# A change to a kernel

A Trainium2 kernel in raw Bass for eight cores. Each change is traced through the code before it is run; then its result is given, and at the end why.

## The inputs

The reference program's inputs, by name, type and shape, before any split over the cores:

~~~text
x: float32 [32, 100, 256]
ctx_1024: float32 [32, 361, 256]
mask_BxS2_if1: int32 [32, 361]
g_xattn: float32 [2]
g_ffn: float32 [2]
L0_xattn_Wq: float32 [256, 256]
L0_xattn_bq: float32 [256]
L0_xattn_Wk: float32 [256, 256]
L0_xattn_bk: float32 [256]
L0_xattn_Wv: float32 [256, 256]
L0_xattn_bv: float32 [256]
L0_xattn_Wo: float32 [256, 256]
L0_xattn_bo: float32 [256]
L0_ffn_w_gate: float32 [768, 256]
L0_ffn_w_up: float32 [768, 256]
L0_ffn_w_down: float32 [256, 768]
L1_xattn_wq: float32 [256, 256]
L1_xattn_wk: float32 [256, 256]
L1_xattn_wv: float32 [256, 256]
L1_xattn_wo: float32 [256, 256]
L1_xattn_rel_bias: float32 [32, 16]
L1_ffn_weight: float32 [256, 256]
~~~

## The kernel

This version passes the check below. Parts that the changes do not touch are left out, as marked.

~~~python
from contextlib import ExitStack, contextmanager
import concourse.bass as bass
from concourse import mybir
F32 = mybir.dt.float32
BF16 = mybir.dt.bfloat16
F32R = mybir.dt.float32r
I32 = mybir.dt.int32
I16 = mybir.dt.int16
U16 = mybir.dt.uint16
ALU = mybir.AluOpType
ACT = mybir.ActivationFunctionType
AX_X = mybir.AxisListType.X
CORES = 8
B, T, D = 32, 100, 256
OWN = B // CORES
# ... lines 16 to 18 left out
C = D // 128
# ... lines 20 to 22 left out
G = 4
NG = B // G
GT = G * T
KC = 121
NKC = 3
PARTS = 3
# ... lines 29 to 65 left out
def stage_setup0(nc, ap, dram, keep, x_first, c_first):
    with ExitStack() as ctx:
        sb = lambda n, s, d=F32: ctx.enter_context(nc.sbuf_tensor(n, s, d))
# ... lines 69 to 92 left out
        with nc.Block() as block:
# ... lines 94 to 115 left out
            def _(dve):
# ... lines 117 to 121 left out
                for n, w in enumerate(raw):
                    dve.wait_ge(high_ready, n + 1)
                    dve.scalar_tensor_tensor(out=keep[w][1][:, :, :], in0=raw[w][:, :, :],
                                             scalar=DK ** -0.5 if w == "wq" else 1.0, in1=keep[w][0][:, :, :],
                                             op0=ALU.mult, op1=ALU.subtract).then_inc(built, 1)
# ... lines 127 to 130 left out
            def _(pool):
                nc.gpsimd.memset(keep["neg_half"][:, :], -0.5).then_inc(built, 1)
# ... lines 133 to 153 left out
def quantise_weights(pool, w4, k, scaled, chain):
# ... lines 155 to 165 left out
    elif step == 1:
        done = pool.tensor_scalar(q, q, ROUND, ROUND, ALU.add, ALU.subtract)
# ... lines 168 to 172 left out
def stage_attn0(nc, ap, dram, keep, w4, ffw, w_gate, xnT, x_first, c_first, c_parts):
# ... lines 174 to 189 left out
    with ExitStack() as ctx:
        sb = lambda n, s, d=F32: ctx.enter_context(nc.sbuf_tensor("b_" + n, s, d))
# ... lines 192 to 198 left out
        st0, mv0, ve0, rstd0 = sb("st0", [T, G, 6]), sb("mv0", [T, G, 2]), sb("ve0", [T, G]), sb("rstd0", [T, G])
# ... lines 200 to 202 left out
        kp, qp = ring("kp", 2, [128, PARTS, C, GT], BF16), ring("qp", 2, [128, PARTS, C, GT], BF16)
# ... lines 204 to 223 left out
        (piece_mm, hi_ready, rest_ready, mid_ready, lo_ready, v_ready, turned, stats0, aggr0, var_eps0, rstd0_ready, xn0_ready,
         w_loaded, ones) = [sem(n) for n in (
             "piece_mm", "hi", "rest", "mid", "lo", "v", "turned", "stats0", "aggr0", "var_eps0", "rstd0", "xn0", "w_loaded",
# ... lines 227 to 275 left out
        with nc.Block() as block:
            @block.sync
            def _(sp):
# ... lines 279 to 313 left out
                def piece(j):
# ... lines 315 to 334 left out
                    if i == K1 + 1 and g > 0:
                        sp.wait_ge(lo_ready, 2 * g)
                        store_parts("q0", qp, g - 1, q_stored)
# ... lines 338 to 551 left out
            def _(act):
# ... lines 553 to 561 left out
                def normalise(g):
                    act.wait_ge(rstd0_ready, g + 1)
                    wait_from_one(act, piece_mm, PIECES * (g - 1) + X1 + 1)
                    for b in range(G):
                        nc.scalar.activation(xn0[:, b, :], x[g % XSLOTS][:, b, :], ACT.Identity, bias=off0[:, b:b + 1],
                                             scale=rstd0[:, b:b + 1]).then_inc(xn0_ready, 1)
                def piece(j):
                    g, i = divmod(j, PIECES)
                    if i == K0 and 0 < g <= NG:
                        middle(g - 1, qp, qrest, 1)
# ... lines 572 to 596 left out
                    elif i in (Q0, Q1):
                        high(j, qp, i - Q0, "bq", q_stored)
# ... lines 599 to 661 left out
            def _(dve):
                def c_below(g):
                    dve.wait_ge(c_high, g + 1)
                    dve.tensor_tensor(c_parts[1], c[g % 2][:, :, :, :].rearrange("p c b n -> p c (b n)"), c_parts[0],
                                      ALU.subtract).then_inc(c_low, 1)
# ... lines 667 to 674 left out
                def below(j, parts, m, bias, rest, n):
# ... lines 676 to 678 left out
                    dve.scalar_tensor_tensor(out=rest[:, m, :], in0=bank(j)[:, 0:GT], scalar=keep[bias][:, m:m + 1],
                                             in1=parts[g % 2][:, 0, m, :], op0=ALU.add, op1=ALU.subtract)\
                        .then_inc(rest_ready, 1)
                def normalise(g, i):
# ... lines 683 to 687 left out
                    elif i == 2:
                        dve.wait_ge(stats0, G * (g + 1))
                        wait_from_one(dve, xn0_ready, G * g)
                        wait_from_one(dve, rstd0_ready, g)
# ... lines 692 to 694 left out
                        dve.tensor_scalar(ve0[:, :], mv0[:, :, 1], EPS, None, ALU.add).then_inc(var_eps0, 1)
                def piece(j):
                    if j >= OWN_FIRST:
                        n, i = divmod(j - OWN_FIRST, OWN_PIECES)
                        if i in (OK0, OK1):
                            dve.wait_ge(hi_ready, 4 * NG + 2 * n + i - OK0 + 1)
                            dve.wait_ge(lo_ready, 2 * NG + n)
                            dve.tensor_tensor(krest[:, i - OK0, 0:S], bank(j)[:, 0:S], kp[n % 2][:, 0, i - OK0, 0:S],
                                              ALU.subtract).then_inc(rest_ready, 1)
# ... lines 704 to 713 left out
                    if i in (K0, K1):
                        below(j, kp, i - K0, "bk", krest, 0)
# ... lines 716 to 725 left out
                    elif i in (X0, X1):
                        dve.wait_ge(turned, sum(BY_ACT(n) for n in range(j + 1)))
                        dve.tensor_tensor(xT[1][:, i - X0, :], bank(j)[:, 0:GT], xT[0][:, i - X0, :], ALU.subtract)\
                            .then_inc(x_low, 1)
                    elif i in (Q0, Q1):
                        below(j, qp, i - Q0, "bq", qrest, 1)
# ... lines 732 to 740 left out
                def greatest(t, h):
# ... lines 742 to 751 left out
                    dve.scalar_tensor_tensor(out=minus[:, STACK + HALF:ROWS], in0=top, scalar=-1.0,
                                             in1=minus[:, STACK:STACK + HALF], op0=ALU.mult, op1=ALU.subtract).then_inc(minus_ready, 1)
# ... lines 754 to 760 left out
                for t in range(B + 2):
# ... lines 762 to 797 left out
                    if tail:
                        dve.wait_ge(onT_ready, t)
                        wait_from_one(dve, xnT_ready, t - 1)
                        dve.tensor_tensor(onT[1][:, :, :], M_[:, 0:C * T].rearrange("p (c n) -> p c n", c=C), onT[0][:, :, :],
                                          ALU.subtract).then_inc(onT_low, 1)
# ... lines 803 to 808 left out
                    if t == B - 1:
                        dve.wait_ge(w_high, 1)
                        dve.tensor_tensor(w_gate[1][:, :], ffw["w_gate"][:, :], w_gate[0][:, :], ALU.subtract)\
                            .then_inc(w_low, 1)
            @block.gpsimd
            def _(pool):
                def turn_variance(g):
                    pool.wait_ge(var_eps0, g + 1)
                    wait_from_one(pool, xn0_ready, G * g)
                    pool.tensor_tensor(rstd0[:, :], ve0[:, :], keep["neg_half"][0:T, 0:G], ALU.pow).then_inc(pow0, 1)
                    pool.wait_ge(pow0, g + 1)
                    pool.tensor_tensor(off0[:, :], mv0[:, :, 0], rstd0[:, :], ALU.mult).then_inc(times0, 1)
                    pool.wait_ge(times0, g + 1)
                    pool.tensor_scalar(off0[:, :], off0[:, :], -1.0, None, ALU.mult).then_inc(rstd0_ready, 1)
# ... lines 823 to 830 left out
                def lowest(g, parts, rest, n):
                    pool.wait_ge(mid_ready, 2 * g + n + 1)
                    pool.tensor_tensor(parts[g % 2][:, 2, :, :], rest[:, :, :], parts[g % 2][:, 1, :, :], ALU.subtract)\
                        .then_inc(lo_ready, 1)
                def piece(j):
                    g, i = divmod(j, PIECES)
                    if j >= OWN_FIRST and (j - OWN_FIRST) % OWN_PIECES == OV1:
                        n = (j - OWN_FIRST) // OWN_PIECES
                        pool.wait_ge(mid_ready, 2 * NG + n + 1)
                        pool.tensor_tensor(kp[n % 2][:, 2, :, 0:S], krest[:, :, 0:S], kp[n % 2][:, 1, :, 0:S], ALU.subtract)\
                            .then_inc(lo_ready, 1)
                    if i == K1 and 0 < g <= NG:
                        lowest(g - 1, qp, qrest, 1)
# ... lines 844 to 854 left out
                for t in range(B + 2):
                    if t > 1:
                        pool.wait_ge(var_eps, t - 1)
                        wait_from_one(pool, xn_ready, t - 2)
                        pool.tensor_tensor(rstd[:, :], ve[:, :], keep["neg_half"][0:T, 0:1], ALU.pow).then_inc(pow1, 1)
# ... lines 860 to 875 left out
def stage_ffn(nc, ap, dram, keep, ffw, w_gate, xnT, up, gate, o_own, sc, late, early, early_loaded):
    with ExitStack() as ctx:
        sb = lambda n, s, d=F32: ctx.enter_context(nc.sbuf_tensor("c_" + n, s, d))
# ... lines 879 to 911 left out
        turn = lambda k: k % 3
        size_by_act = lambda k: k % 3 == 0
        with nc.Block() as block:
            @block.sync
            def _(sp):
# ... lines 917 to 920 left out
                sp.dma_start(early["wf"], ap["wf"].rearrange("(c p) n -> p c n", p=128)).then_inc(early_loaded["wf"], 16)
# ... lines 922 to 929 left out
            def _(pool):
                def split_again(t):
# ... lines 932 to 934 left out
                    pool.tensor_tensor(xq[t % 2][1][:, :, :], x(t), xq[t % 2][0][:, :, :], ALU.subtract).then_inc(xq_again, 1)
# ... lines 936 to 940 left out
                pool.tensor_tensor(w_gate[1][:, :], ffw["w_down"][:, :], w_gate[0][:, :], ALU.subtract).then_inc(down_low, 1)
                pool.wait_ge(both_scaled, 1)
                for k in range(CH):
                    if turn(k) == BY_POOL:
# ... lines 945 to 971 left out
            def _(act):
# ... lines 973 to 1010 left out
                for k in range(CH):
                    wait_from_one(act, o_ready, k - RING + 1)
                    nc.scalar.activation(go[k % RING], chunk(gate, k), ACT.Copy, scale=sc["inv"][:, 3:4]).then_inc(go_ready, 1)
                    if turn(k) == BY_ACT:
                        nc.scalar.activation(uo[k % RING], chunk(up, k), ACT.Copy, scale=sc["inv"][:, 2:3]).then_inc(uo_act, 1)
            @block.vector
            def _(dve):
# ... lines 1018 to 1033 left out
                def integers(t):
# ... lines 1035 to 1043 left out
                    dve.tensor_scalar(rows, rows, ROUND, None, ALU.subtract).then_inc(xi_ready, 1)
                def low(t):
                    dve.wait_ge(x_high, t + 1)
                    dve.tensor_tensor(xq[t % 2][1][:, :, :], x(group(0, t)), xq[t % 2][0][:, :, :], ALU.subtract)\
# ... lines 1048 to 1078 left out
                for t in range(NG):
# ... lines 1080 to 1083 left out
                    if t == 1:
                        dve.wait_ge(w_high, 1)
                        dve.tensor_tensor(w_up[1][:, :], ffw["w_up"][:, :], w_up[0][:, :], ALU.subtract).then_inc(w_low, 1)
# ... lines 1087 to 1114 left out
                for k in range(CH):
                    wait_from_one(dve, o_ready, k - RING + 1)
                    if turn(k) == BY_DVE:
                        dve.tensor_scalar(uo[k % RING], chunk(up, k), sc["inv"][:, 2:3], None, ALU.mult).then_inc(uo_dve, 1)
                    dve.wait_ge((uo_dve, uo_pool, uo_act)[turn(k)], k // 3 + 1)
# ... lines 1120 to 1131 left out
def stage_own(nc, ap, out, dram, keep, ffw, w_down, o_own, sc, early, early_loaded, stored):
# ... lines 1133 to 1135 left out
    with ExitStack() as ctx:
        sb = lambda n, s, d=F32: ctx.enter_context(nc.sbuf_tensor("h_" + n, s, d))
# ... lines 1138 to 1143 left out
        wq, wf, x1, bias, below = early["wq"], early["wf"], early["x1"], early["bias"], place("w_gate", 0)
        w1 = {"wo1": place("w_up", 0), "sign": sb("sign", [128, C, D])}
# ... lines 1146 to 1161 left out
        st0, mv0, ve0, rstd0 = sb("st0", [T, 1, 6]), sb("mv0", [T, 1, 2]), sb("ve0", [T, 1]), sb("rstd0", [T, 1])
        q32, qp = sb("q32", [128, C, T]), slots("qp", [128, PARTS, C, T], BF16)
# ... lines 1164 to 1168 left out
        x1_loaded, w_loaded, wf_loaded, bias_loaded = [early_loaded[n] for n in ("x1", "wq", "wf", "bias")]
        (wo_loaded, above, signed, o_ready0, oq_high, oq_ready,
         w_high, w_low, y_mm0, x2_ready, stats0, aggr0, var_eps0, rstd0_ready, rows_ready, rowsT_mm, r_high, r_ready, q_mm,
         q32_ready, q_hi, q_rest, q_mid, q_lo) = [sem(n) for n in (
             "wo_loaded", "above", "signed",
             "o0", "oq_high", "oq", "w_high", "w_low", "y_mm0", "x2", "stats0", "aggr0", "var_eps0", "rstd0", "rows", "rowsT_mm",
             "r_high", "r", "q_mm", "q32", "q_hi", "q_rest", "q_mid", "q_lo")]
# ... lines 1176 to 1186 left out
            return rest * t + (sum(n not in ON_PE for n in range(i)) if i >= 0 else
                               -sum(n not in ON_PE for n in range(2 * NP + i, 2 * NP)))
        QUARTER = H // 4
        def select(copy, u, part, done):
            heads = slice(QUARTER * part, QUARTER * (part + 1))
            copy(ks[u][STACK:ROWS, heads, :], keep["select"][STACK:ROWS, heads].rearrange("p (h n) -> p h n", n=1)
                 .to_broadcast([2 * HALF, QUARTER, S])).then_inc(done, 1)
        def back(u, k, n):
            return (u - n) % SLOTS, k + (u - n) // SLOTS
        with nc.Block() as block:
            @block.sync
            def _(sp):
                def load_v(t):
                    sp.dma_start(va[t][:, 0:2, :, :].rearrange("p a h d -> p a (h d)"),
                                 dram["v1"][t, 0:2 * KC, :].rearrange("(a p) n -> p a n", p=KC)).then_inc(v_loaded[t], 16)
                    sp.dma_start(va[t][0:S - 2 * KC, 2, :, :].rearrange("p h d -> p (h d)"),
                                 dram["v1"][t, 2 * KC:S, :]).then_inc(v_loaded[t], 16)
                load_stack(sp, ks[0], dram["k1"], K_ORDER, 0, loaded[0])
                sp.dma_start(w1["wo1"][:, :, :], ap["wo1"].rearrange("(c p) n -> p c n", p=128)).then_inc(wo_loaded, 16)
                load_v(0)
                load_stack(sp, ks[1], dram["k1"], K_ORDER, 1, loaded[1])
                def store_q(t):
                    sp.wait_ge(q_lo, t + 1)
                    sp.dma_start(dram["q1"][t].rearrange("a (m p) n -> p a m n", p=128), qp[t][:, :, :, :])\
                        .then_inc(q_stored[t], 16)
                def load_q(t):
                    sp.wait_ge(q_stored[t], 16)
                    load_stack(sp, qs[t], dram["q1"], Q_ORDER, t, loaded[t])
                store_q(0)
                store_q(1)
                load_q(0)
                load_q(1)
                for t in range(2, OWN):
                    store_q(t)
                    load_q(t)
                    load_stack(sp, ks[t], dram["k1"], K_ORDER, t, loaded[t])
                    load_v(t - 1)
                load_v(OWN - 1)
                for t in range(OWN):
                    sp.wait_ge(x4_ready, t + 1)
                    sp.dma_start(out[t, :, :], x4[t][:, :]).then_inc(stored[t], 16)
                for t in range(OWN):
                    sp.wait_ge(stored[t], 16)
            @block.tensor
            def _(pe):
                def down(t):
                    pe.wait_ge(oq_ready, t + 1)
                    wait_from_one(pe, x2_ready, t - 1)
                    split_product(nc, Y[t % 2], [lambda c, a=a: oq[t % 2][a][:, c, :] for a in range(2)],
                                  [lambda c, a=a: w_down[a][:, c * D:(c + 1) * D] for a in range(2)], FC).then_inc(y_mm0, 1)
                def turn(t):
                    pe.wait_ge(rows_ready, t + 1)
                    wait_from_one(pe, r_ready, t - 1)
                    for c in range(C):
                        last = transpose(nc, XT[t % 2][:, c, :], rows[:, c * 128:(c + 1) * 128], keep["ident"][0:T, 0:T])
                    last.then_inc(rowsT_mm, 1)
                def queries(t):
                    pe.wait_ge(w_low, 1)
                    pe.wait_ge(r_ready, t + 1)
                    wait_from_one(pe, q32_ready, t)
                    for m in range(C):
                        last = split_product(
# ... lines 1249 to 1261 stand in the diff
                        pe.wait_ge(loaded[u], 16 * NSTACK * (k + 1))
                    wait_from_one(pe, top_ready, n - 1)
                    nc.tensor.matmul(SC[j % 2][:, 0:S], qs[u][0:STACK, HALF * h + j, :], ks[u][0:STACK, HALF * h + j, :],
                                     start=True, stop=True).then_inc(s_mm, 1)
                def turn_minus(t, h):
                    pe.wait_ge(minus_ready, 2 * t + h + 1)
                    nc.tensor.matmul(OP[0:ROWS, 4 * T:5 * T], minus[:, :], keep["ones_ident"][0:T, :],
                                     start=True, stop=True, skip_group_check=True)\
                        .then_inc(m_mm, 1)
                def shifted(t, u, h, i):
                    n = 2 * NP * t + NP * h + i
                    if i == 0:
                        pe.wait_ge(m_ready, 2 * t + h + 1)
                    pair = NP * h + i
                    if (pair - 2) % (2 * NP) in ON_PE:
                        wait_from_one(pe, p_ready, n - 1)
                    else:
                        wait_from_one(pe, added, pairs_added(t, pair - 1))
                    for a in range(2):
                        head = HALF * h + 2 * i + a
                        if pair in ON_PE:
                            pe.wait_ge(bias_low, ON_PE.index(pair) + 1)
                            for low, part in enumerate(bias2):
                                nc.tensor.matmul(ST[i % 2][0:KC, a, 0:NKC * T], ident_r[:, :],
                                                 part[:, 2 * ON_PE.index(pair) + a, :], start=not low, stop=False,
                                                 skip_group_check=True)
                        for c in range(NKC):
                            rows = min(KC, S - c * KC)
                            last = nc.tensor.matmul(ST[i % 2][0:rows, a, c * T:(c + 1) * T],
                                                    ks[u][:, head, c * KC:c * KC + rows], qs[u][:, head, :],
                                                    start=pair not in ON_PE, stop=True, skip_group_check=True)
                    last.then_inc(st_mm, 1)
                def weighted_v(t, u, k, g, minus_read):
                    pe.wait_ge(m_ready, minus_read)
                    pe.wait_ge(p_ready, 2 * NP * t + 2 * g + 2)
                    if g == 0:
                        pe.wait_ge(v_loaded[u], 2 * 16 * (k + 1))
                        wait_from_one(pe, o_ready, t)
                    for c in range(NKC):
                        rows = min(KC, S - c * KC)
                        for j in range(4):
                            last = nc.tensor.matmul(OP[32 * j:32 * j + DV, g * T:(g + 1) * T],
                                                    va[u][0:rows, c, 4 * g + j, :],
                                                    p[(2 * g + j // 2) % NP][0:rows, j % 2, c * T:(c + 1) * T],
                                                    start=(c == 0), stop=(c == NKC - 1), tile_position=(0, 32 * j),
                                                    skip_group_check=True)
                    last.then_inc(pv_mm, 1)
                def turn_o(t):
                    pe.wait_ge(o_ready, t + 1)
                    wait_from_one(pe, x4_ready, t)
                    for g in range(4):
                        last = transpose(nc, M_[0:T, g * 128:(g + 1) * 128], o_sb[:, g * T:(g + 1) * T],
                                         keep["ident"][:, :])
                    last.then_inc(oT_mm, 1)
                def turn_rows(src, ready, t, done):
                    pe.wait_ge(ready, t + 1)
                    for c in range(C):
                        last = transpose(nc, M_[:, c * T:(c + 1) * T], src[:, c * 128:(c + 1) * 128],
                                         keep["ident"][0:T, 0:T])
                    last.then_inc(done, 1)
                def product(lhs, ready, w, t, done):
                    pe.wait_ge(ready, t + 1)
# ... lines 1324 to 1326 left out
                def step(t, u, k, main=True, ahead=True, tail=True, behind=True):
                    after = (t + 1, (u + 1) % SLOTS, k + (u + 1) // SLOTS)
                    for i in range(2 * NP):
# ... lines 1330 to 1340 left out
                        elif main and ahead:
                            if t == 0:
                                pe.wait_ge(selected1, 4)
                            else:
                                pe.wait_ge(selected, 4 if t == 1 else 6)
                            if t == SLOTS - 2:
                                pe.wait_ge(selected3, 2)
                            shifted(*after[0:2], 0, 0)
                        if i == 0 and behind:
                            pe.wait_ge(signed, 1)
                            product(xnT, xnT_ready, w1["sign"], t - 2, f_mm)
                        if i == 1 and tail:
                            weighted_v(t - 1, *back(u, k, 1), 3, 2 * t + (1 if main else 0))
                        if i == 3 and main:
                            weighted_v(t, u, k, 0, 2 * t + 2)
                        if i == 3 and tail:
                            turn_rows(on, on_ready, t - 1, onT_mm)
                        if i == 4 and tail:
                            pe.wait_ge(wo_loaded, 16)
                            product(onT, onT_ready, w1["wo1"], t - 1, y_mm)
                        if i == 5 and main:
                            weighted_v(t, u, k, 1, 2 * t + 2)
                            if ahead:
                                turn_minus(t + 1, 0)
                        if i == 7 and main:
                            weighted_v(t, u, k, 2, 2 * t + (3 if ahead else 2))
                        if i == 7 and tail:
                            turn_rows(xn, xn_ready, t - 1, xnT_mm)
                for j in range(HALF):
                    scores(0, 0, 0, 0, j)
                pe.wait_ge(zeroed, 4)
                turn_minus(0, 0)
                for j in range(HALF):
                    scores(0, 0, 0, 1, j)
                pe.wait_ge(selected0, 4)
                shifted(0, 0, 0, 0)
                for t in range(4):
                    step(t, t, 0, ahead=t < OWN - 1, tail=t > 0, behind=t > 1)
                for t in range(4, OWN + 2):
                    step(t, t % SLOTS, t // SLOTS, main=t < OWN, ahead=t < OWN - 1, tail=t <= OWN)
            @block.scalar
            def _(act):
                def quantise(t):
                    wait_from_one(act, oq_ready, t - 1)
                    nc.scalar.activation(o[t % 2][:, :, :], o_own[:, :, T * t:T * (t + 1)], ACT.Copy, scale=sc["inv"][:, 4:5])\
                        .then_inc(o_ready0, 1)
                    act.wait_ge(o_ready0, t + 1)
                    wait_from_one(act, y_mm0, t - 1)
                    nc.scalar.copy(oq[t % 2][0][:, :, :], o[t % 2][:, :, :]).then_inc(oq_high, 1)
                def rows_high(t):
                    act.wait_ge(rowsT_mm, t + 1)
                    wait_from_one(act, q_mm, t - 1)
                    nc.scalar.copy(r[t % 2][0][:, :, :], XT[t % 2]).then_inc(r_high, 1)
                def query_parts(t):
                    act.wait_ge(q_mm, t + 1)
                    wait_from_one(act, q_lo, t)
                    nc.scalar.copy(q32[:, :, :], QP).then_inc(q32_ready, 1)
                    act.wait_ge(q32_ready, t + 1)
                    nc.scalar.copy(qp[t][:, 0, :, :], q32[:, :, :]).then_inc(q_hi, 1)
                    act.wait_ge(q_rest, t + 1)
                    nc.scalar.copy(qp[t][:, 1, :, :], q32[:, :, :]).then_inc(q_mid, 1)
                quantise(0)
# ... lines 1403 to 1415 stand in the diff
                    act.wait_ge(m_mm, 2 * t + h + 1)
                    nc.scalar.copy(qs[u][STACK:ROWS, HALF * h:HALF * (h + 1), :],
                                   OP[STACK:ROWS, 4 * T:5 * T].rearrange("p (a n) -> p a n", a=1)
                                   .to_broadcast([2 * HALF, HALF, T])).then_inc(m_ready, 1)
                def turned_out(dst, mm, t, ready):
                    act.wait_ge(mm, t + 1)
                    nc.scalar.copy(dst[:, :, :], M_[:, 0:C * T].rearrange("p (c n) -> p c n", c=C)).then_inc(ready, 1)
                def step(t, u, k, main=True, ahead=True, tail=True):
                    for i in range(2 * NP):
                        if t == 0 and i % 2 == 0:
                            select(nc.scalar.copy, 1, i // 2, selected1)
                        if t == 1 and i in (0, 2):
                            select(nc.scalar.copy, SLOTS - 1, 2 + i // 2, selected3)
                        if i == 1 and tail:
                            act.wait_ge(pv_mm, 4 * t)
                            nc.scalar.copy(o_sb[:, :], OP[:, 0:4 * T]).then_inc(o_ready, 1)
                        if i == 2 and main:
                            place_minus(t, u, 1)
                        if i == 6 and main and ahead:
                            place_minus(t + 1, (u + 1) % SLOTS, 0)
                        if main and i in ON_PE:
                            act.wait_ge(st_mm, 2 * NP * t + i + 1)
                            wait_from_one(act, pv_mm, 4 * t + i // 2 - 1)
                            nc.scalar.activation(p[i % NP][:, :, :], ST[i % 2][0:KC, :, 0:NKC * T], ACT.Exp)\
                                .then_inc(p_ready, 1)
                        elif main:
                            act.wait_ge(added, pairs_added(t, i + 1))
                            nc.scalar.activation(p[i % NP][:, :, :], p[i % NP][:, :, :], ACT.Exp).then_inc(p_ready, 1)
                        if i == 3 and tail:
                            turned_out(onT, onT_mm, t - 1, onT_ready)
                        if i == 7 and tail:
                            turned_out(xnT, xnT_mm, t - 1, xnT_ready)
                place_minus(0, 0, 0)
                act.wait_ge(bias_loaded, 16 * len(BIAS_ROWS))
                nc.scalar.copy(ident_r[:, :], keep["ident"][0:KC, 0:KC]).then_inc(bias_high, 1)
                for n, pair in enumerate(ON_PE):
                    nc.scalar.copy(by_chunk(bias2[0][:, 2 * n:2 * n + 2, :]), turned(2 * pair, 2)).then_inc(bias_high, 1)
                for t in range(OWN + 1):
                    step(t, t % SLOTS, t // SLOTS, main=t < OWN, ahead=t < OWN - 1, tail=t > 0)
            @block.vector
            def _(dve):
                def oq_low(t):
                    dve.wait_ge(oq_high, t + 1)
                    dve.tensor_tensor(oq[t % 2][1][:, :, :], o[t % 2][:, :, :], oq[t % 2][0][:, :, :], ALU.subtract)\
                        .then_inc(oq_ready, 1)
                def finish(t):
                    dve.wait_ge(y_mm0, t + 1)
                    dve.scalar_tensor_tensor(out=x2[t][:, :], in0=Y[t % 2], scalar=sc["unit"][0:T, 2:3],
                                             in1=x1[:, t, :], op0=ALU.mult, op1=ALU.add).then_inc(x2_ready, 1)
                    dve.wait_ge(x2_ready, t + 1)
                    layernorm_stats(dve, lambda b: x2[t][:, :], 1, st0, mv0, ve0, (stats0, aggr0, var_eps0, go), t)
                def normalise(t):
                    dve.wait_ge(rstd0_ready, t + 1)
                    wait_from_one(dve, rowsT_mm, t)
                    dve.tensor_scalar(rows[:, :], x2[t][:, :], mv0[:, 0, 0:1], rstd0[:, 0:1], ALU.subtract, ALU.mult)\
                        .then_inc(rows_ready, 1)
                def rows_low(t):
                    dve.wait_ge(r_high, t + 1)
                    dve.tensor_tensor(r[t % 2][1][:, :, :], XT[t % 2], r[t % 2][0][:, :, :], ALU.subtract).then_inc(r_ready, 1)
# ... lines 1475 to 1506 stand in the diff
                    dve.wait_ge(s_mm, n + 1)
                    dve.sem_inc(go, 1)
                    dve.tensor_tensor_reduce(biased[j % 2][:, :], SC[j % 2][:, 0:S], bias[0:T, HALF * h + j, 0:S], 1.0, -3.0e38,
                                             ALU.add, ALU.max, top[h][:, j:j + 1]).then_inc(top_ready, 1)
                def minus_high(t, h):
                    n = 2 * t + h
                    dve.wait_ge(top_ready, HALF * (n + 1))
                    wait_from_one(dve, m_mm, n)
                    dve.tensor_scalar(minus[:, STACK:STACK + HALF], top[h][:, :], -1.0, None, ALU.mult).then_inc(high_ready, 1)
                def minus_low(t, h):
                    dve.wait_ge(high_ready, 2 * t + h + 1)
                    dve.scalar_tensor_tensor(out=minus[:, STACK + HALF:ROWS], in0=top[h][:, :], scalar=-1.0,
                                             in1=minus[:, STACK:STACK + HALF], op0=ALU.mult, op1=ALU.subtract).then_inc(minus_ready, 1)
                def add_bias(t, h, i):
                    n = 2 * t + h
                    dve.wait_ge(st_mm, NP * n + i + 1)
                    wait_from_one(dve, pv_mm, 2 * (n - 1) + i // 2 + 1)
                    dve.tensor_tensor(by_chunk(p[i][:, :, :]), by_chunk(ST[i % 2][0:KC, :, 0:NKC * T]),
                                      turned(HALF * h + 2 * i, 2), ALU.add).then_inc(added, 1)
                def step(t, u, k, main=True, ahead=True, tail=True, behind=True):
                    oT = M_[0:T, :].rearrange("p (h d) -> p h d", d=32)
                    for i in range(2 * NP):
                        h = i // NP
                        if main and ahead:
                            greatest(t + 1, h, 2 * (i % NP))
                        if i == 0 and main:
                            minus_low(t, 1)
                        if i == 1 and behind:
                            v, uses = back(u, k, 2)
                            dve.wait_ge(f_mm, t - 1)
                            dve.scalar_tensor_tensor(out=x4[v][:, :], in0=M_[0:T, 0:D], scalar=keep["gates"][0:T, 3:4],
                                                     in1=x3[:, :], op0=ALU.mult, op1=ALU.add).then_inc(x4_ready, 1)
                        if i == 3 and tail:
                            dve.wait_ge(oT_mm, t)
                            dve.reciprocal(rsum[:, :], oT[:, :, DK]).then_inc(rsum_ready, 1)
                        if i == 4 and main and ahead:
                            minus_low(t + 1, 0)
                        if i == 5 and tail:
                            v, uses = back(u, k, 1)
                            dve.wait_ge(y_mm, t)
                            dve.scalar_tensor_tensor(out=x3[:, :], in0=M_[0:T, 0:D], scalar=keep["gates"][0:T, 1:2],
                                                     in1=x2[v][:, :], op0=ALU.mult, op1=ALU.add).then_inc(x3_ready, 1)
                        if i == 6 and tail:
                            dve.wait_ge(aggr, t)
                            dve.tensor_scalar(ve[:, :], mv[:, :, 1], EPS, None, ALU.add).then_inc(var_eps, 1)
                        if main and ahead:
                            greatest(t + 1, h, 2 * (i % NP) + 1)
                        if i == 3 and tail:
                            dve.wait_ge(rsum_ready, t)
                            dve.tensor_tensor(on[:, :].rearrange("p (h d) -> p h d", h=H), oT[:, :, 0:DK],
                                              rsum[:, :].rearrange("p (h n) -> p h n", n=1).to_broadcast([T, H, DK]),
                                              ALU.mult).then_inc(on_ready, 1)
                        if i == 5 and tail:
                            dve.wait_ge(x3_ready, t)
                            dve.bn_stats(st[:, 0, :], x3[:, :]).then_inc(stats, 1)
                        if main and i not in ON_PE:
                            add_bias(t, h, i % NP)
                        if i == 5 and tail:
                            dve.wait_ge(stats, t)
                            dve.sem_inc(go, 1)
                            dve.bn_aggr(mv[:, 0, :], st[:, 0, :]).then_inc(aggr, 1)
                        if i == 6 and tail:
                            dve.wait_ge(rstd_ready, t)
                            dve.tensor_scalar(xn[:, :], x3[:, :], mv[:, 0, 0:1], rstd[:, 0:1],
                                              ALU.subtract, ALU.mult).then_inc(xn_ready, 1)
                        if i % NP == NP - 1 and main and ahead:
                            minus_high(t + 1, h)
                for h in range(2):
                    for j in range(HALF):
                        greatest(0, h, j)
                    minus_high(0, h)
                    if h == 0:
                        minus_low(0, 0)
                for n, pair in enumerate(ON_PE):
                    dve.wait_ge(bias_high, n + 2)
                    dve.tensor_tensor(by_chunk(bias2[1][:, 2 * n:2 * n + 2, :]), turned(2 * pair, 2),
                                      by_chunk(bias2[0][:, 2 * n:2 * n + 2, :]), ALU.subtract).then_inc(bias_low, 1)
                for t in range(OWN + 2):
# ... lines 1585 to 1599 stand in the diff
                        pool.wait_ge(selected, 4 * (u - 2) + part + 1)
                def rsqrt(t):
                    pool.wait_ge(var_eps, t + 1)
                    pool.tensor_tensor(rstd[:, :], ve[:, :], keep["neg_half"][0:T, 0:1], ALU.pow).then_inc(rstd_ready, 1)
                for t in range(OWN):
                    rsqrt(t)
def program(nc, ap, out):
    dram = {n: nc.dram_tensor("scratch_" + n, s, d).ap() for n, s, d in (
        ("mask_row", (B, T), BF16),
        ("q0", (NG, PARTS, D, GT), BF16), ("k0", (NG, PARTS, D, GT), BF16),
        ("k1", (OWN, PARTS, D, S), BF16), ("v1", (OWN, S, H * DV), F32),
        ("line", (H, LINE), F32),
        ("q1", (OWN, PARTS, D, T), BF16),
        ("x1", (OWN, T, D), F32), ("xn1T", (C, 128, B, T), F32),
    )}
    out_stored = [nc.alloc_semaphore(name=f"out_stored{u}") for u in range(4)]
    with ExitStack() as ctx:
        sb = lambda n, s, d=F32: ctx.enter_context(nc.sbuf_tensor(n, s, d))
        keep = {"ident": sb("ident", [128, 128]), "ones_ident": sb("ones_ident", [T + 1, T], BF16),
                "select": sb("select", [STACK + 2 * HALF, H]),
                "neg_half": sb("neg_half", [128, 4]), "gates": sb("gates", [128, 4]), "absmax": sb("absmax", [128, B])}
        with ExitStack() as ffn:
            sbf = lambda n, s, d=F32: ffn.enter_context(nc.sbuf_tensor(n, s, d))
            sc = {"stat": sbf("stat", [128, 2, NG]), "stat2": sbf("stat2", [128, FC // 2 * NG]), "unit": sbf("unit", [128, 3]),
                  "part": sbf("part", [128, 5]), "max": sbf("max", [128, 5]), "scale": sbf("scale", [128, 5]),
                  "inv": sbf("inv", [128, 5])}
            ffw = {n: sbf("t_" + n, [128, FC * D]) for n in ("w_down", "w_gate", "w_up")}
            w_gate = [sbf(f"w_gate_{part}", [128, FC * D], F32R) for part in ("high", "low")]
            rowsT = sbf("xnT", [128, G, C, T])
            xnT = [rowsT[:, u, :, :] for u in range(G)]
            with ExitStack() as first:
                sb0 = lambda n, s, d=F32: first.enter_context(nc.sbuf_tensor(n, s, d))
                keep0 = {"mask": sb0("mask_i", [B, T], I32), "causal_rows": sb0("causal_rows", [T, T], BF16),
                         "causal_rhs": sb0("causal_rhs", [T + 1, 4, T], BF16),
                         "line": sb0("line", [H, LINE]),
                         "bq": sb0("bq_sb", [128, C]), "bk": sb0("bk_sb", [128, C]),
                         "bv": sb0("bv_sb", [T, D]), "bo": sb0("bo_sb", [T, D])}
                keep0.update((w, [sb0(f"{w}_{part}", [128, C, D], F32R) for part in ("high", "low")]) for w in ("wv", "wq", "wo"))
                spare = lambda a, n, m: [t[:, a:a + n * m].rearrange("p (c n) -> p c n", c=n) for t in w_gate]
                keep0["wk"], c_parts = spare(C * GT, C, D), spare(0, C, GT)
                keep0.update(keep)
                names = ("w_gate", "w_up", "w_down")
                w4 = {"names": names, "q": {n: sb0("q_" + n, [128, FC * D]) for n in names},
                      "scale": {n: sb0("scale_" + n, [128, FC * D // BL]) for n in names},
                      "inv": {n: sb0("inv_" + n, [128, FC * D // BL]) for n in names}}
                x_first, c_first = sb0("x_first", [T, G, D]), sb0("c_first", [128, C, G, T])
                stage_setup0(nc, ap, dram, keep0, x_first, c_first)
                stage_attn0(nc, ap, dram, keep0, w4, ffw, w_gate, xnT, x_first, c_first, c_parts)
            o_own = sbf("o_own", [128, FC, GT])
            late = sbf("late", [128, 4 * C * GT + 2 * FC * D], F32R)
            x1 = ffw["w_down"][0:T, C * D:(C + OWN) * D].rearrange("p (t n) -> p t n", t=OWN)
            wq = ffw["w_down"][:, 0:C * D].rearrange("p (c n) -> p c n", c=C)
            wf = rowsT[:, :, :, :].rearrange("p b c n -> p (b c n)")[:, 0:C * D].rearrange("p (c n) -> p c n", c=C)
            bias = late[0:KC, 0:H * NKC * KC].bitcast(F32).rearrange("p (h n) -> p h n", h=H)
            early = {"x1": x1, "wq": wq, "wf": wf, "bias": bias}
            early_loaded = {n: nc.alloc_semaphore(name="early_" + n) for n in early}
            with nc.sbuf_tensor("up", [128, FC, B * T], F32) as up, nc.sbuf_tensor("gate", [128, FC, B * T], F32) as gate:
                stage_ffn(nc, ap, dram, keep, ffw, w_gate, xnT, up, gate, o_own, sc, late, early, early_loaded)
            stage_own(nc, ap, out, dram, keep, ffw, w_gate, o_own, sc, early, early_loaded, out_stored)
def host_arrays(i):
    import numpy as np
    rows = lambda w: np.ascontiguousarray(w)
    tiles = lambda w: rows(w.reshape(-1, 128, w.shape[1]).transpose(1, 0, 2).reshape(128, -1))
# ... lines 1663 to 1674 left out
    a["wf"] = rows(i["L1_ffn_weight"].T)
# ... lines 1676 to 1703 left out
~~~

## The check

Each version is built for the chip and then run in the instruction-level simulator with its race detector on. The run must end, and the outputs must be finite and agree with the reference within bounds. A version can fail by a data race, a semaphore race, a deadlock, NaN or inf, wrong values, a read of memory that it has not written, or a refusal by the build. The simulator fills memory that was never written with NaN and refuses most reads of bytes that still belong to an earlier tile. The race detector takes semaphore waits and drains, with what follows from them, as order. Queue order serves between TensorE's matmuls and transposes, except in the row-tile case below; on another engine it does not order a compute instruction's write after an earlier compute instruction's read, whatever the distance. It also counts as data races, when nothing orders them, two engines on one PSUM bank and 32-partition quadrant, reads included; two matmuls from different row tiles of one tiling mode into one bank and quadrant; and two Pool instructions in which different Q7 cores both read or both write the same 16 partitions, the cores being counted from each operand's start partition. A wait on an engine's compute instruction covers its earlier compute instructions. Most reads of SBUF or PSUM bytes last written under another tensor's name are refused, padding included.

## Change 1, to the kernel above

~~~diff
--- before.py
+++ after.py
@@ -1249,13 +1249,12 @@
                             nc, QP[:, m, :], [lambda c, a=a: wq2[a][:, c, m * 128:(m + 1) * 128] for a in range(2)],
                             [lambda c, a=a: r[t % 2][a][:, c, :] for a in range(2)], C)
                     last.then_inc(q_mm, 1)
-                for t in range(OWN + 2):
-                    if t < OWN:
-                        down(t)
-                    if 0 < t <= OWN:
-                        turn(t - 1)
-                    if t > 1:
-                        queries(t - 2)
+                down(0)
+                for t in range(OWN):
+                    if t + 1 < OWN:
+                        down(t + 1)
+                    turn(t)
+                    queries(t)
                 def scores(t, u, k, h, j):
                     n = 2 * HALF * t + HALF * h + j
                     if j == 0 and h == 0:
@@ -1403,13 +1402,12 @@
                 quantise(1)
                 act.wait_ge(w_loaded, 16)
                 nc.scalar.copy(wq2[0][:, :, :], wq[:, :, :]).then_inc(w_high, 1)
-                for t in range(OWN + 2):
-                    if 0 < t <= OWN:
-                        rows_high(t - 1)
-                    if t < OWN - 2:
-                        quantise(t + 2)
-                    if t > 1:
-                        query_parts(t - 2)
+                quantise(2)
+                for t in range(OWN):
+                    rows_high(t)
+                    if t + 3 < OWN:
+                        quantise(t + 3)
+                    query_parts(t)
                 for part in range(4):
                     select(nc.scalar.copy, 0, part, selected0)
                 def place_minus(t, u, h):
@@ -1475,32 +1473,33 @@
                 def query_rest(t):
                     dve.wait_ge(q_hi, t + 1)
                     dve.tensor_tensor(q32[:, :, :], q32[:, :, :], qp[t][:, 0, :, :], ALU.subtract).then_inc(q_rest, 1)
+                dve.wait_ge(wf_loaded, 16)
+                dve.tensor_scalar(below[:, :, :], wf[:, :, :], 0.0, None, ALU.is_lt).then_inc(above, 1)
+                dve.tensor_scalar(w1["sign"][:, :, :], wf[:, :, :], 0.0, None, ALU.is_gt).then_inc(above, 1)
+                dve.wait_ge(above, 2)
+                dve.tensor_tensor(w1["sign"][:, :, :], w1["sign"][:, :, :], below[:, :, :], ALU.subtract).then_inc(signed, 1)
                 oq_low(0)
                 dve.memset(OP[:, :], 0.0).then_inc(zeroed, 1)
                 dve.memset(minus[:, 0:STACK], 0.0).then_inc(zeroed, 1)
                 oq_low(1)
                 dve.wait_ge(x1_loaded, 16)
-                for t in range(OWN + 2):
+                for t in range(OWN + 1):
+                    if t > 0:
+                        rows_low(t - 1)
+                    if t > 1:
+                        query_rest(t - 2)
                     if t < OWN:
                         finish(t)
                     if t == 0:
                         dve.wait_ge(w_high, 1)
                         dve.tensor_tensor(wq2[1][:, :, :], wq[:, :, :], wq2[0][:, :, :], ALU.subtract).then_inc(w_low, 1)
-                    if 0 < t <= OWN:
-                        rows_low(t - 1)
                     if t < OWN:
                         normalise(t)
                     if t < OWN - 2:
                         oq_low(t + 2)
-                    if t > 1:
-                        query_rest(t - 2)
+                query_rest(OWN - 1)
                 for u in range(2):
                     dve.memset(ST[u][96:KC, :, (NKC - 1) * T:NKC * T], 0.0).then_inc(zeroed, 1)
-                dve.wait_ge(wf_loaded, 16)
-                dve.tensor_scalar(below[:, :, :], wf[:, :, :], 0.0, None, ALU.is_lt).then_inc(above, 1)
-                dve.tensor_scalar(w1["sign"][:, :, :], wf[:, :, :], 0.0, None, ALU.is_gt).then_inc(above, 1)
-                dve.wait_ge(above, 2)
-                dve.tensor_tensor(w1["sign"][:, :, :], w1["sign"][:, :, :], below[:, :, :], ALU.subtract).then_inc(signed, 1)
                 dve.wait_ge(bias_loaded, 16 * len(BIAS_ROWS))
                 def greatest(t, h, j):
                     n = 2 * HALF * t + HALF * h + j
@@ -1585,15 +1584,16 @@
                     step(t, t % SLOTS, t // SLOTS, main=t < OWN, ahead=t < OWN - 1, tail=0 < t <= OWN, behind=t > 1)
             @block.gpsimd
             def _(pool):
-                for t in range(OWN + 2):
-                    if t < OWN:
-                        pool.wait_ge(var_eps0, t + 1)
-                        pool.tensor_tensor(rstd0[:, :], ve0[:, :], keep["neg_half"][0:T, 0:1], ALU.pow).then_inc(rstd0_ready, 1)
-                    if t > 1:
-                        pool.wait_ge(q_mid, t - 1)
-                        pool.tensor_tensor(qp[t - 2][:, 2, :, :], q32[:, :, :], qp[t - 2][:, 1, :, :], ALU.subtract)\
-                            .then_inc(q_lo, 1)
-                        pool.wait_ge(q_lo, t - 1)
+                def inverse_root(t):
+                    pool.wait_ge(var_eps0, t + 1)
+                    pool.tensor_tensor(rstd0[:, :], ve0[:, :], keep["neg_half"][0:T, 0:1], ALU.pow).then_inc(rstd0_ready, 1)
+                inverse_root(0)
+                for t in range(OWN):
+                    if t + 1 < OWN:
+                        inverse_root(t + 1)
+                    pool.wait_ge(q_mid, t + 1)
+                    pool.tensor_tensor(qp[t][:, 2, :, :], q32[:, :, :], qp[t][:, 1, :, :], ALU.subtract).then_inc(q_lo, 1)
+                    pool.wait_ge(q_lo, t + 1)
                 for u in range(2, SLOTS):
                     for part in range(4 if u < SLOTS - 1 else 2):
                         select(pool.tensor_copy, u, part, selected)
~~~

### Trace

1. Hunks in order.
   - PE: `down(0)` is issued first, then per trip `down(t + 1)`, `turn(t)`, `queries(t)`. This touches banks Y, XT and QP and semaphores y_mm0, rowsT_mm and q_mm.
   - ACT: `quantise(2)` is issued before the loop, then per trip `rows_high(t)`, `quantise(t + 3)`, `query_parts(t)`. This touches o, oq, r[..][0], q32 and qp.
   - DVE, start: the block that forms `below` and `w1["sign"]` moves ahead of `oq_low(0)`, under wf_loaded, above and signed.
   - DVE, loop: OWN + 1 trips in the order `rows_low(t-1)`, `query_rest(t-2)`, `finish(t)`, w_low (t = 0), `normalise(t)`, `oq_low(t+2)`. After it comes `query_rest(OWN - 1)`.
   - Pool: `inverse_root(0)`, then per trip `inverse_root(t + 1)` and the third part of qp, with q_mid, q_lo and rstd0_ready.
   OWN = 32 // 8 = 4.

2. Moved sign block. Does it read before its data arrives or change its own ordering? `dve.wait_ge(wf_loaded, 16)` precedes both reads of wf, and `dve.wait_ge(above, 2)` precedes the subtraction. The PE reader still waits with `pe.wait_ge(signed, 1)`. The wf load is issued in the earlier stage on `early_loaded["wf"]`, so waiting for it first needs nothing from this stage. `below` is `place("w_gate", 0)`; other tenants of that place are in left-out lines, so nothing is concluded about them. Operands are unchanged.

3. Does the first DVE trip still find its inputs? `oq_low(0)` needs oq_high 1 and `oq_low(1)` needs 2, from `quantise(0)` and `quantise(1)`. At t = 0, `finish(0)` waits for y_mm0 >= 1. PE's `down(0)` needs oq_ready 1, which `oq_low(0)` gives. ACT then does w_high and `quantise(2)`, which asks for oq_ready >= 1 and y_mm0 >= 1, both reachable. DVE writes wq2[1] after w_high 1. `normalise(0)` needs rstd0_ready 1, and Pool's `inverse_root(0)` needs only var_eps0 1. `oq_low(2)` needs oq_high 3, from `quantise(2)`. The trip completes: rows_ready 1, oq_ready 3, w_low 1.

4. PE trip 0. `down(1)` needs oq_ready 2, met. `turn(0)` needs rows_ready 1 and gives rowsT_mm 1. `queries(0)` needs w_low 1 and r_ready 1. ACT's `rows_high(0)` waits for rowsT_mm 1 and gives r_high 1. DVE at t = 1 begins with `rows_low(0)`, which waits for r_high 1 and gives r_ready 1. `queries(0)` then gives q_mm 1.

5. Does `finish(t)` overwrite mv0 or ve0 under a reader? `finish(1)` rewrites what `normalise(0)` read. Before it stands `rows_low(0)` with r_high 1, which follows rowsT_mm 1, which follows rows_ready 1, the completion of `normalise(0)`. Pool's read of ve0 is covered by rstd0_ready 1, on which `normalise(0)` waited. The chain holds.

6. DVE t = 1, remainder. `finish(1)` needs y_mm0 2, from `down(1)`. `normalise(1)` needs rstd0_ready 2 and rowsT_mm 1. Pool's trip 0 runs `inverse_root(1)` ahead of its q_mid wait, so rstd0_ready reaches 2. `oq_low(3)` needs oq_high 4. ACT's `quantise(3)` stands before `query_parts(0)` and needs oq_ready >= 2 and y_mm0 >= 2, both met. So DVE reaches t = 2.

7. ACT after `quantise(3)` enters `query_parts(0)`. It waits for q_mm 1, met by step 4, copies QP to q32, waits for q32_ready 1, writes `qp[0][:, 0]` and gives q_hi 1. Next comes `act.wait_ge(q_rest, t + 1)`, that is q_rest >= 1. Which instruction gives it? Only `query_rest(0)` on DVE: `dve.tensor_tensor(q32...).then_inc(q_rest, 1)`.

8. Where is `query_rest(0)` in the DVE stream? `if t > 1: query_rest(t - 2)` puts it at t = 2, directly behind `rows_low(1)`. `rows_low(1)` begins with `dve.wait_ge(r_high, t + 1)`, that is r_high >= 2. The printed increments of r_high are in `rows_high`, one per call. Only `rows_high(0)` has run, so the count is 1. `rows_high(1)` belongs to ACT's trip 1, behind the whole of `query_parts(0)`.

9. Can a later instruction pass either wait? Each wait sits in its own engine's instruction stream, and the work behind it is not issued before it is satisfied. The Trainium skill's PSUM page calls the ScalarE and VectorE queues strict FIFO. ACT therefore stands at q_rest >= 1 with q_rest = 0, and DVE stands at r_high >= 2 with r_high = 1. ACT needs `query_rest(0)`, which is behind DVE's wait. DVE needs `rows_high(1)`, which is behind ACT's wait. The cycle is closed.

10. Did the removed order contain the same cycle? There ACT at t = 2 issued `rows_high(1)` and then `query_parts(0)`, while DVE at t = 2 issued `rows_low(1)` and later `query_rest(0)`. Both put rows 1 ahead of query 0. The new ACT loop puts query 0 ahead of rows 1, and the new DVE loop keeps rows 1 first. This is a mismatch of one trip.

11. The other engines at that point. PE's `down(2)` has oq_ready 3 and x2_ready >= 1. `turn(1)` has rows_ready 2 and gives rowsT_mm 2, so `rows_high(1)` lacks nothing but its turn on ACT. `queries(1)` waits for r_ready 2 and stops. Pool waits for q_mid 1, which ACT would give only after q_rest. SP's `store_q(0)` waits for q_lo 1. None of them can release ACT or DVE.

12. Possible earlier faults. XT[0] is read by ACT in `rows_high(0)` and by DVE in `rows_low(0)` only after r_high 1. `turn(1)` writes XT[1], the other slot. `down(2)` rewrites Y[0] under `wait_from_one(pe, x2_ready, 1)`, after `finish(0)` read it. q32 is written once before the stop. The bank placement of Y, XT and QP is in left-out lines and shows no fault here.

13. Weighing. The moved sign block, the mv0 reuse and the PE order close in the printed lines. The cycle in steps 7 to 9 depends on no timing and arises on the second own-row round. The forecast is that the run stops with ACT waiting on q_rest 1 and DVE on r_high 2, a deadlock on every schedule.

Verdict before the run: it deadlocks (chance of passing: 2 in 100).

### Result

The version deadlocked.

~~~text
DeadlockException: Deadlock detected!
simulate(): machine quiescent with 12 timeline(s) still parked — deadlock:
  Core 0: ACT waits for DVE, DVE waits for ACT.
  Core 0: ACT is stuck at I-9954 (TensorCopy, kernel.py:1400): h_q_rest (Sem129) is 0 and must be >= 1. DVE I-10157 (TensorTensor, kernel.py:1475) would add 1, but comes 1 instruction after I-10155, where DVE is stuck; 3 more instructions would add to it.
  Core 0: DVE is stuck at I-10155 (TensorTensor, kernel.py:1472): h_r_high (Sem124) is 1 and must be >= 2. ACT I-9956 (TensorCopy, kernel.py:1392) would add 1, but comes 1 instruction after I-9954, where ACT is stuck; 2 more instructions would add to it.
  Core 0: PL is stuck at I-10574 (TensorTensor, kernel.py:1595): h_q_mid (Sem130) is 0 and must be >= 1. ACT I-9954 (TensorCopy, kernel.py:1400) would add 1, but ACT is stuck at it; 3 more instructions would add t
~~~

## Trying a fix

Steps 8 and 9 found this: ACT is parked at h_q_rest 0 of 1 and DVE at h_r_high 1 of 2. The new DVE loop sets `rows_low(t - 1)` before `query_rest(t - 2)`. A repair must put the query first, matching ACT's new order.

~~~diff
--- before.py
+++ after.py
@@ -1485,8 +1485,8 @@
                 dve.wait_ge(x1_loaded, 16)
                 for t in range(OWN + 1):
+                    if t > 1:
+                        query_rest(t - 2)
                     if t > 0:
                         rows_low(t - 1)
-                    if t > 1:
-                        query_rest(t - 2)
                     if t < OWN:
                         finish(t)
~~~

`query_rest(0)` then needs only q_hi 1, so ACT leaves `query_parts(0)` and reaches `rows_high(1)` for `rows_low(1)`. Later rounds repeat this, and `query_rest(OWN - 1)` still follows `rows_low(OWN - 1)`. `rows_low` still precedes `finish`, keeping the order for mv0. No count or space changes. The remaining risk is a race that the deadlock hid, likeliest over `below`, now written early in a place whose other tenants are left out. That risk is moderate to small. Chance of passing: 88 in 100.

The patched version passed the check.

The run confirms that the exchange of the two calls ends the deadlock and that no race shows over `below` in its place; the patched version was not run on a chip. The patch cures the fault and adds no wait. It keeps every reordering of the change and also exchanges this pair, which the change had left in its old order. `rows_low(t - 1)` now stands behind `query_rest(t - 2)`, but its r_high count already came after that query's q_hi on ACT. The statement that a repair must put the query first is too strong: issuing `rows_high(t + 1)` ahead of `query_parts(t)` on ACT, as before the change, would also remove this cycle, but it would take back the change's order there.

## Why change 1 failed

The rule comes from the code and the message: each engine passes its waits in program order, so a wait must not stand ahead of the work that the other engine needs before it can give the count. Before the change, ACT and DVE agreed on the order of rows and queries. A chip would hang too: the Trainium skill's page on debugging hangs lists an unsatisfiable set of semaphore waits as a cause, and no timing frees this one.

The trace in hindsight. The forecast of the deadlock was right. Steps 7 to 9 decided it and hold, and step 11's Pool wait also matches the message. Step 2 left the tenants of `place("w_gate", 0)` open, and step 12 left open the banks of Y, XT and QP, both for left-out lines. The patched version keeps the moved sign block and the new PE order and passed the check, which settles both doubts for the simulator only. The run named no second fault.

To carry over. When loops on two engines that exchange counts in both directions are reordered, write out the issue order of the paired calls on each engine and check that no wait of one stands ahead of the increment the other needs first.
